# A change to a kernel

A Trainium2 kernel in raw Bass. Each change is traced through the code before it is run; then its result is given, and at the end why.

## The inputs

From the reference program:

~~~python
kernel_name = 'mk_gnn_preln_d4_gnn_r32_41ba97'
~~~

The reference program's inputs, by name, type and shape:

~~~text
x: float32 [3125, 128]
src: int32 [103125]
dst: int32 [103125]
edge_attr_64: float32 [103125, 64]
edge_type_100: int32 [103125]
L0_gnn_msg_w1: float32 [192, 128]
L0_gnn_msg_b1: float32 [128]
L0_gnn_msg_w2: float32 [128, 128]
L0_gnn_msg_b2: float32 [128]
L0_gnn_upd_w1: float32 [256, 128]
L0_gnn_upd_b1: float32 [128]
L0_gnn_upd_w2: float32 [128, 128]
L0_gnn_upd_b2: float32 [128]
L1_gnn_W: float32 [128, 128]
L1_gnn_attn: float32 [256]
L1_gnn_rel_emb: float32 [100, 1]
L2_gnn_W: float32 [128, 128]
L2_gnn_b: float32 [128]
L3_gnn_W_self: float32 [128, 128]
L3_gnn_b_self: float32 [128]
L3_gnn_W_neigh: float32 [128, 128]
L3_gnn_b_neigh: float32 [128]
~~~

## The kernel

This version passes the check below. Parts that the changes do not touch are left out, as marked.

~~~python
from contextlib import ExitStack
import concourse.bass as bass
from concourse import mybir
F32 = mybir.dt.float32
F16 = mybir.dt.float16
BF16 = mybir.dt.bfloat16
I32 = mybir.dt.int32
ALU = mybir.AluOpType
ACT = mybir.ActivationFunctionType
AX = mybir.AxisListType
ds = bass.ds
P = 128
D = 128
N = 3125
NT = -(-N // P)
NP = NT * P
# ... lines 17 to 38 left out
BANK = 512
CUTS = [(a, min(a + BANK, NP)) for a in range(0, NP, BANK)]
# ... lines 41 to 47 left out
class Chain:
    def __init__(self, eng, sem, count=None):
        self.eng, self.sem, self.value = eng, sem, [0] if count is None else count
    def __call__(self, ins):
        ins.then_inc(self.sem, 1)
        self.value[0] += 1
        self.eng.wait_ge(self.sem, self.value[0])
def build(nc, x, src, dst, ea, et, w1, b1, w2, b2, u1, c1, u2, c2,
# ... lines 56 to 60 left out
    with ExitStack() as top:
        def tsb(name, shape, dt=F32):
            return top.enter_context(nc.sbuf_tensor(name, shape, dt))
        def sem(name):
            return top.enter_context(nc.semaphore(name))
        X = tsb("X", [P, NT, D])
        H = tsb("H", [P, NT, D])
        HT = tsb("HT", [P, NP])
        ident = tsb("ident", [P, P])
        iota128 = tsb("iota128", [P, P])
        stats = tsb("stats", [P, NT, 6])
        mv = tsb("mv", [P, NT, 2])
        rstd = tsb("rstd", [P, NT])
        nbias = tsb("nbias", [P, NT])
        eps = tsb("eps", [P, 1])
        ones = tsb("ones", [P, P])
# ... lines 77 to 80 left out
        S = tsb("S", [P, NT + 1, D + 1])
        wl = {}
# ... lines 83 to 91 left out
        mid = ExitStack()
        def msb(name, shape, dt=F32):
            return mid.enter_context(nc.sbuf_tensor(name, shape, dt))
        tilei = msb("tilei", [1, 3, TT], I32)
        keep = msb("keep", [P, TT])
        PN = msb("PN", [P, NT + 1, 3, D], BF16)
        s_ln = {name: sem("ln_" + name) for name in ("stats", "root", "h", "turned", "copied", "chain")}
# ... lines 99 to 146 stand in the diff
            lo = sb("lo", [P, 2, EC])
            tile = sb("tile", [P, 2, EC])
            binf = sb("binf", [P, EC])
# ... lines 150 to 163 left out
            with ExitStack() as ctx:
# ... lines 165 to 168 left out
                def fb(name, shape, dt=F32):
                    return ctx.enter_context(nc.sbuf_tensor(name, shape, dt))
# ... lines 171 to 199 left out
                tp = ctx.enter_context(nc.psum_tensor("ln_tp0", [P, 2, BANK], F32))
# ... lines 201 to 205 left out
                s_ld = sem("p_weights")
                s_pd = sem("p_padding")
                s_z = sem("p_zero_row")
# ... lines 209 to 212 left out
                s_mm = sem("p_counted")
                s_hc = sem("p_counts_copied")
# ... lines 215 to 351 left out
                            nc.vector.tensor_copy(HT[:, 4 * g * P:(4 * g + k) * P], tp[:, g % 2, 0:k * P]).then_inc(s_ln["copied"], 1)
# ... lines 353 to 471 left out
                    nc.tensor.transpose(hist[:, 0, P:2 * P], wl["W1"][:], ident[:]).then_inc(s_w, 1)
# ... lines 473 to 558 left out
                def load(eng, i, b, h):
                    c0 = (i * 2 + h) * CH
                    eav = ea[0:(P - 1) * EC, :].rearrange("(p c) d -> p c d", c=EC)
                    eng.dma_start(ef[0:PW, b, h, :, :], eav[0:PW, ds(c0, CH), :]).then_inc(s_row[b][h], 16)
                    eng.dma_start(ef[PW:P - 1, b, h, :, :], eav[PW:P - 1, ds(c0, CH), :]).then_inc(s_row[b][h], 16)
# ... lines 564 to 598 left out
                    def turned(i, h, first):
                        n = i * 2 + h
                        if not first:
                            act.wait_ge(s_lk, n - 1)
                        act.wait_ge(s_tt, n + 1)
                        nc.scalar.activation(ohT[:, h, 0:3, :], tq[:, 0:3, :], ACT.Copy)
                        nc.scalar.activation(ohT[0:QP, h, 3, :], tq[0:QP, 3, :], ACT.Copy).then_inc(s_ot, 1)
# ... lines 606 to 813 left out
        with ExitStack() as ctx:
            def sb(name, shape, dt=F32):
                return ctx.enter_context(nc.sbuf_tensor(name, shape, dt))
# ... lines 817 to 857 left out
            def load(eng, m, r):
                eng.dma_start(rt[:, 2 * r:2 * r + 2, :, :].rearrange("p k j w -> p (k j) w"),
                              sv[ds(m, 1)].squeeze(0)).then_inc(s_rt[r], 16)
# ... lines 861 to 873 left out
                def step(i, k):
                    n = i * RING + k
                    rows = loads(nc, mybir.EngineType.SP, tilei[0:1, 2, ds(n * G, G)], DUMMY + SUMS * G - 1)
                    for j in range(G):
                        sp.wait_ge(s_acc, n * G + j + 1)
                        sp.dma_start(ar[:, ds(rows[j], P, NT), :].rearrange("a p c -> p a c"),
                                     acc[:, k % SUMS, j, :].rearrange("p (a c) -> p a c", a=2)).then_inc(s_w[k % SUMS], 16)
# ... lines 881 to 1005 left out
                def step(i, k, first):
                    one, two = not (first and k < 1), not (first and k < 2)
                    turn(i, k, first)
                    if one:
                        tiles(back(i, k, 1), back(i, k, 2) if two else None, first)
                    if two:
                        group_sums(*back(i, k, 2), first)
# ... lines 1013 to 1022 left out
            def _(dve):
# ... lines 1024 to 1103 left out
                add(LOOPS - 1, RING - 1, False)
                sums(LOOPS - 1, RING - 3, False, place(LOOPS - 1, RING - 3))
                for k in (RING - 2, RING - 1):
                    for j in range(G):
                        collect(LOOPS - 1, k, False, j)
                    sums(LOOPS - 1, k, False, place(LOOPS - 1, k))
        mid.close()
# ... lines 1111 to 1119 stand in the diff
            DG = lay.enter_context(nc.sbuf_tensor("DG", [P, NP], F32))
            R = 5
            assert NT % R == 0
            blocks = ExitStack()
            ab = blocks.enter_context(nc.sbuf_tensor("ab", [P, R, NT, P], F32))
            s_ab = [sem("m_load%d" % r) for r in range(R)]
            with ExitStack() as ctx:
                def sb(name, shape, dt=F32):
                    return ctx.enter_context(nc.sbuf_tensor(name, shape, dt))
                def pb(name, shape, dt=F32):
                    return ctx.enter_context(nc.psum_tensor(name, shape, dt))
# ... lines 1131 to 1138 left out
                tp = pb("u_tp", [P, 2, BANK])
                mm = pb("u_mm", [P, 2, BANK])
                po = pb("u_po", [P, 2, BANK])
                hp = pb("u_hp", [P, BANK])
                pss = pb("u_pss", [P, BANK // 2, 2])
                s_t = sem("u_sums_turned")
# ... lines 1145 to 1147 left out
                s_h = sem("u_hidden")
                s_y = sem("u_hidden_02")
                s_hc = sem("u_hidden_done")
                s_o = sem("u_out")
                s_x = sem("u_x")
                s_sq = sem("u_root")
                s_nb = sem("u_scales")
                s_nh = sem("u_nodes")
                s_nt = sem("u_nodes_turned")
                s_nc = sem("u_nodes_copied")
# ... lines 1158 to 1164 left out
                def tiles(c):
                    return range(4 * c, min(4 * c + 4, NT))
                @block.sync
                def _(sp):
                    for r in range(R):
                        sp.dma_start(ab[:, r, :, :], arv[0, r, :, :, :]).then_inc(s_ab[r], 16)
# ... lines 1171 to 1206 left out
                    def nodes(c):
                        if c >= 1:
                            pe.wait_ge(s_nc, c)
                        pe.wait_ge(s_nh, c + 1)
                        for t in tiles(c):
                            last = nc.tensor.transpose(hp[:, t % 4 * P:(t % 4 + 1) * P], H[:, t, :], ident[:])
                        last.then_inc(s_nt, 1)
# ... lines 1214 to 1240 left out
                def _(act):
# ... lines 1242 to 1256 left out
                    def root(c):
                        t = tiles(c)
                        act.wait_ge(s_x, c + 1)
                        act.wait_ge(s_ch, 2 * c + 2)
                        nc.scalar.activation(rstd[:, t[0]:t[0] + len(t)], mv[:, t[0]:t[0] + len(t), 1], ACT.Sqrt,
                                             bias=eps[:, 0:1]).then_inc(s_sq, 1)
                    def normal(c):
                        act.wait_ge(s_nb, c + 1)
                        for t in tiles(c):
                            last = nc.scalar.activation(H[:, t, :], X[:, t, :], ACT.Relu, bias=nbias[:, t:t + 1],
                                                        scale=rstd[:, t:t + 1])
# ... lines 1268 to 1281 left out
                def _(dve):
# ... lines 1283 to 1290 left out
                    def update(c):
# ... lines 1292 to 1294 left out
                        nc.vector.tensor_tensor(X[:, t[0]:t[0] + k, :], X[:, t[0]:t[0] + k, :],
                                                po[:, c % 2, 0:k * P].rearrange("p (t d) -> p t d", d=D), ALU.add).then_inc(s_x, 1)
                        dve.wait_ge(s_x, c + 1)
# ... lines 1298 to 1303 left out
                    def scale(c):
                        t = tiles(c)
                        a, b = t[0], t[0] + len(t)
                        dve.wait_ge(s_sq, c + 1)
                        nc.vector.reciprocal(rstd[:, a:b], rstd[:, a:b]).then_inc(s_rc, 1)
                        dve.wait_ge(s_rc, c + 1)
                        nc.vector.scalar_tensor_tensor(nbias[:, a:b], mv[:, a:b, 0], -1.0, rstd[:, a:b],
                                                       ALU.mult, ALU.mult).then_inc(s_nb, 1)
                    def copy(c):
                        a, b = CUTS[c]
                        dve.wait_ge(s_nt, c + 1)
                        nc.vector.tensor_copy(HT[:, a:b], hp[:, 0:b - a]).then_inc(s_nc, 1)
# ... lines 1316 to 1318 left out
                    for c in range(NC + 2):
                        if c + 1 < NC:
                            leaky(c + 1)
                        if c < NC:
                            update(c)
                        if 1 <= c < NC + 1:
                            scale(c - 1)
                        if c >= 2:
                            copy(c - 2)
                    dve.wait_ge(s_pe, 1)
                    nc.vector.tensor_copy(sd[:], pss[:, 0:NT, 1])
# ... lines 1330 to 1335 stand in the diff
                    dve.wait_ge(s_pe, 3)
                    link(nc.vector.tensor_scalar(mn[:, 0:1], hp[:, P:P + 1], -1.0, None, ALU.add))
                    nc.vector.tensor_scalar(ss[:, 2, :], ss[:, 0, :], mn[:, 0:1], None, ALU.subtract)
            with ExitStack() as ctx:
                un = ctx.enter_context(nc.sbuf_tensor("un", [P, NT, P], F32))
                MXv = MX[:].rearrange("p (q d) -> p q d", q=NT)
                BIG = 1e30
                s_ld = s_ab
                s_un = sem("m_where_no_edge")
                s_mx = sem("m_max")
                s_ago = sem("m_act_passed")
                block = ctx.enter_context(nc.Block())
                @block.sync
                def _(sp):
                    def load(s, r):
                        sp.dma_start(ab[:, r, :, :], arv[0, ds(s, 1), :, :, :].squeeze(0)).then_inc(s_ld[r], 16)
                    with sp.Fori(1, NT // R) as i:
                        for r in range(R):
                            sp.wait_ge(s_un, ((i - 1) * R + r) * 2 + 2)
                            load(i * R + r, r)
                @block.scalar
                def _(act):
                    def step(i, first):
                        for r in range(R):
                            s = i * R + r
                            act.wait_ge(s_ld[r], i * 16 + 16)
                            for h, (a, b) in enumerate(HALF):
                                if not (first and r == 0):
                                    act.wait_ge(s_mx, s * 2 + h - 1)
                                act.sem_inc(s_ago, 1)
                                nc.scalar.activation(un[:, a:b, :], ab[:, r, a:b, :], ACT.Relu, bias=ss[:, 2, ds(s, 1)],
                                                     scale=-BIG).then_inc(s_un, 1)
# ... lines 1368 to 1372 left out
                    def step(s, first):
                        for h, (a, b) in enumerate(HALF):
                            dve.wait_ge(s_un, s * 2 + h + 1)
                            if not first:
                                dve.wait_ge(s_mx, s * 2 + h - 1)
                            nc.vector.scalar_tensor_tensor(MXv[:, a:b, :], un[:, a:b, :], ss[:, 2, ds(s, 1)], MXv[:, a:b, :],
                                                           ALU.subtract, ALU.min).then_inc(s_mx, 1)
# ... lines 1380 to 1384 left out
            DN = lay.enter_context(nc.sbuf_tensor("DN", [P, 2, BANK], F32))
            with ExitStack() as ctx:
# ... lines 1387 to 1389 left out
                tp = ctx.enter_context(nc.psum_tensor("x_tp", [P, 2, BANK], F32))
                pr = ctx.enter_context(nc.psum_tensor("x_pr", [2 * NT, BANK], F32))
                s_t = sem("x_turned")
# ... lines 1393 to 1412 left out
                def _(dve):
                    link = Chain(dve, s_chain, chained)
                    for c, (a, b) in enumerate(CUTS):
                        dve.wait_ge(s_t, c + 1)
# ... lines 1417 to 1419 left out
                    dve.wait_ge(s_r, len(CUTS))
# ... lines 1421 to 1431 left out
                    nc.vector.tensor_scalar(dinv[:, 2, :], DEG[:], 1.0, None, ALU.add).then_inc(s_rd, 1)
# ... lines 1433 to 1435 left out
                def _(act):
                    act.wait_ge(s_rd, 1)
                    nc.scalar.activation(dinv[:, 1, :], dinv[:, 2, :], ACT.Sqrt).then_inc(s_a, 1)
                @block.sync
                def _(sp):
                    sp.dma_start(bbc[:], bb2.partition_broadcast(P)).then_inc(s_l, 16)
                    sp.wait_ge(s_l, 16)
                    sp.wait_ge(s_mc, 1)
                    sp.dma_start(nodes_row.rearrange("a (t p) -> (a t) p", p=P), dT[:]).then_inc(s_b, 16)
                    sp.wait_ge(s_b, 16)
                    sp.dma_start(RB[:].rearrange("p a n -> p (a n)"),
# ... lines 1447 to 1604 stand in the diff
        NSG = NT // SG
        assert NT % SG == 0
        PIECE = [(c, g) for c in range(NC) for g in range(NSG)] * 2
        s_gld = [sem("g_load%d" % r) for r in range(SLOTS)]
        s_gpc = sem("g_pieces_used")
# ... lines 1610 to 1616 left out
        def gsb(name, shape, dt=F32):
            return gat.enter_context(nc.sbuf_tensor(name, shape, dt))
        ab = gsb("gab", [P, SLOTS, SG, BANK])
        hw = gsb("ghw", [P, NT, D])
        self_ = gsb("g_own", [P, NT, D])
        AG = gsb("g_sums", [P, 2, BANK])
        def tiles(c):
            return range(4 * c, min(4 * c + 4, NT))
        def load_piece(sp, m):
            c, g = PIECE[m]
            a, b = CUTS[c]
            sp.dma_start(ab[:, m % SLOTS, :, 0:b - a],
                         arv[0, g * SG:(g + 1) * SG, :, a // P:b // P, :].rearrange("s p q c -> p s (q c)")).then_inc(s_gld[m % SLOTS], 16)
        def gather_chunk(pe, num, turn, c, between):
# ... lines 1631 to 1634 left out
            for s in range(NT):
                m = n * NSG + s // SG
                if s % SG == 0:
                    pe.wait_ge(s_gld[m % SLOTS], 16 * (m // SLOTS + 1))
# ... lines 1639 to 1642 left out
                if s % SG == SG - 1:
                    last.then_inc(s_gpc, 1)
# ... lines 1645 to 1655 left out
        def copy_sums(act, num, turn, c):
            a, b = CUTS[c]
            n = turn * NC + c
            act.wait_ge(s_gpc, (n + 1) * NSG)
            if c >= 2:
                act.wait_ge(s_gt, n - 1)
            nc.scalar.activation(AG[:, c % 2, 0:b - a], num[:, c % 2, 0:b - a], ACT.Copy).then_inc(s_ga, 1)
        def weigh(pe, zp, turn, c, w):
            n = turn * NC + c
            if c >= 2:
                pe.wait_ge(s_gw, n - 1)
            for t in tiles(c):
# ... lines 1668 to 1677 stand in the diff
            def pb(name, shape, dt=F32):
                return ctx.enter_context(nc.psum_tensor(name, shape, dt))
            Z = sb("c_z", [P, 2, BANK])
            Q = sb("c_q", [P, 2, BANK])
            V = sb("c_v", [P, 2, BANK])
            zp = pb("c_zp", [P, 2, BANK])
            num = pb("c_num", [P, 2, BANK])
            tn = pb("c_tn", [P, 2, BANK])
# ... lines 1686 to 1709 stand in the diff
                    last.then_inc(s_nt, 1)
                for c in range(NC):
                    weigh(pe, zp, 0, c, "W2")
                for c in range(NC):
# ... lines 1714 to 1716 left out
                    if c >= 2:
                        between[14] = lambda c=c: nodes(c - 2)
                    gather_chunk(pe, num, 0, c, between)
# ... lines 1720 to 1723 left out
            def _(act):
                def stationary(c):
                    act.wait_ge(s_gz, c + 1)
                    for t in tiles(c):
                        last = nc.scalar.activation(hw[:, t, :], zp[:, c % 2, t % 4 * P:(t % 4 + 1) * P], ACT.Copy,
                                                    scale=dinv[:, 0, t:t + 1])
                    last.then_inc(s_gw, 1)
                def exp(c):
                    w = CUTS[c][1] - CUTS[c][0]
                    act.wait_ge(s_zm, c + 1)
# ... lines 1734 to 1743 stand in the diff
                    last.then_inc(s_nh, 1)
                for c in range(NC):
                    stationary(c)
                for c in range(NC):
                    copy_sums(act, num, 0, c)
                    exp(c)
                    nodes(c)
            @block.vector
            def _(dve):
# ... lines 1753 to 1759 left out
                def mish(c):
# ... lines 1761 to 1772 left out
                    dve.wait_ge(s_e, c + 1)
                    link(nc.vector.scalar_tensor_tensor(q, q, 2.0, q, ALU.add, ALU.mult))
                    link(nc.vector.tensor_scalar(v, q, 2.0, None, ALU.add))
                    nc.vector.reciprocal(v, v)
                    link(nc.vector.tensor_tensor(z, z, q, ALU.mult))
                    link(nc.vector.tensor_tensor(z, z, v, ALU.mult))
                    xs = X[:, t0:t0 + k, :].rearrange("p t d -> p (t d)")
                    nc.vector.tensor_tensor(xs, xs, z, ALU.add).then_inc(s_gx, 1)
                    dve.wait_ge(s_gx, c + 1)
                    for u in tiles(c):
                        last = nc.vector.bn_stats(stats[:, u, :], X[:, u, :])
                    link(last)
# ... lines 1785 to 1797 stand in the diff
                for c in range(NC):
                    mish(c)
                    if c >= 1:
                        nodes(c - 1)
                nodes(NC - 1)
        with ExitStack() as ctx:
            def sb(name, shape, dt=F32):
                return ctx.enter_context(nc.sbuf_tensor(name, shape, dt))
            def pb(name, shape, dt=F32):
                return ctx.enter_context(nc.psum_tensor(name, shape, dt))
            Z = sb("Z3", [P, 2, BANK])
            zp = pb("f_zp", [P, 2, BANK])
            num = pb("f_num", [P, 2, BANK])
# ... lines 1811 to 1817 left out
            def _(sp):
                for m in range(NC * NSG + SLOTS, 2 * NC * NSG):
                    sp.wait_ge(s_gpc, m - SLOTS + 1)
                    load_piece(sp, m)
                for c in range(NC):
                    sp.wait_ge(s_gx, NC + c + 1)
                    a, b = CUTS[c]
                    if c < NC - 1:
                        sp.dma_start(out[a:b, :].rearrange("(t p) d -> p t d", p=P), X[:, a // P:b // P, :]).then_inc(s_out, 16)
                    else:
                        sp.dma_start(out[a:N, :], X[0:NR, NT - 1, :]).then_inc(s_out, 16)
# ... lines 1829 to 1852 left out
            def _(act):
                for c in range(NC):
                    act.wait_ge(s_gz, NC + c + 1)
                    k = len(tiles(c))
                    nc.scalar.activation(hw[:, 4 * c:4 * c + k, :].rearrange("p t d -> p (t d)"), zp[:, c % 2, 0:k * P],
                                         ACT.Copy).then_inc(s_gw, 1)
                for c in range(NC):
                    copy_sums(act, num, 1, c)
# ... lines 1861 to 1905 left out
~~~

## The check

Each version is built for the chip and then run in the instruction-level simulator with its race detector on. The run must end, and the outputs must be finite and agree with the reference within bounds. A version can fail by a data race, a semaphore race, a deadlock, NaN or inf, wrong values, a read of memory that it has not written, or a refusal by the build. The simulator fills memory that was never written with NaN and refuses most reads of bytes that still belong to an earlier tile. The race detector takes semaphore waits and drains, with what follows from them, as order. Queue order serves between TensorE's matmuls and transposes, except in the row-tile case below; on another engine it does not order a compute instruction's write after an earlier compute instruction's read, whatever the distance. It also counts as data races, when nothing orders them, two engines on one PSUM bank and 32-partition quadrant, reads included; two matmuls from different row tiles of one tiling mode into one bank and quadrant; and two Pool instructions in which different Q7 cores both read or both write the same 16 partitions, the cores being counted from each operand's start partition. A wait on an engine's compute instruction covers its earlier compute instructions. Most reads of SBUF or PSUM bytes last written under another tensor's name are refused, padding included.

## Change 1, to the kernel above

~~~diff
--- before.py
+++ after.py
@@ -99,48 +99,6 @@
         s_chain = sem("dve_chain")
         chained = [0]
         NQ = -(-NT // 4)
-        def layernorm(r, ahead=None):
-            with ExitStack() as ctx:
-                tp = ctx.enter_context(nc.psum_tensor("ln_tp%d" % r, [P, 2, BANK], F32))
-                block = ctx.enter_context(nc.Block())
-                if ahead:
-                    @block.sync
-                    def _(sp):
-                        ahead(sp)
-                @block.vector
-                def _(dve):
-                    link = Chain(dve, s_ln["chain"], [2 * r])
-                    for t in range(NT):
-                        last = nc.vector.bn_stats(stats[:, t, :], X[:, t, :])
-                    link(last)
-                    for t in range(NT):
-                        last = nc.vector.bn_aggr(mv[:, t, :], stats[:, t, :])
-                    last.then_inc(s_ln["stats"], 1)
-                    dve.wait_ge(s_ln["root"], r + 1)
-                    link(nc.vector.reciprocal(rstd[:], rstd[:]))
-                    nc.vector.scalar_tensor_tensor(nbias[:], mv[:, :, 0], -1.0, rstd[:],
-                                                   ALU.mult, ALU.mult).then_inc(s_ln["stats"], 1)
-                    for g in range(NQ):
-                        k = min(4, NT - 4 * g)
-                        dve.wait_ge(s_ln["turned"], r * NQ + g + 1)
-                        nc.vector.tensor_copy(HT[:, 4 * g * P:(4 * g + k) * P], tp[:, g % 2, 0:k * P]).then_inc(s_ln["copied"], 1)
-                @block.scalar
-                def _(act):
-                    act.wait_ge(s_ln["stats"], 2 * r + 1)
-                    nc.scalar.activation(rstd[:], mv[:, :, 1], ACT.Sqrt, bias=eps[:, 0:1]).then_inc(s_ln["root"], 1)
-                    act.wait_ge(s_ln["stats"], 2 * r + 2)
-                    for t in range(NT):
-                        nc.scalar.activation(H[:, t, :], X[:, t, :], ACT.Relu, bias=nbias[:, t:t + 1],
-                                             scale=rstd[:, t:t + 1]).then_inc(s_ln["h"], 1)
-                @block.tensor
-                def _(pe):
-                    for t in range(NT):
-                        pe.wait_ge(s_ln["h"], r * NT + t + 1)
-                        if t % 4 == 0 and t >= 8:
-                            pe.wait_ge(s_ln["copied"], r * NQ + t // 4 - 1)
-                        last = nc.tensor.transpose(tp[:, t // 4 % 2, (t % 4) * P:(t % 4 + 1) * P], H[:, t, :], ident[:])
-                        if t % 4 == 3 or t == NT - 1:
-                            last.then_inc(s_ln["turned"], 1)
         with ExitStack() as srt:
             def sb(name, shape, dt=F32):
                 return srt.enter_context(nc.sbuf_tensor(name, shape, dt))
@@ -1111,9 +1069,8 @@
         arv = ar.rearrange("a (s p q) c -> a s p q c", p=P, q=NT)
         HALF = [(0, 12), (12, NT)]
         assert HALF[0][1] * P % BANK == 0
-        PIECES = [[(a, b) for a, b in CUTS if lo_ * P <= a < hi_ * P] for lo_, hi_ in HALF]
         with ExitStack() as lay:
-            ss = lay.enter_context(nc.sbuf_tensor("ss", [P, 4, NT], F32))
+            ss = lay.enter_context(nc.sbuf_tensor("ss", [P, 5, NT], F32))
             sd = lay.enter_context(nc.sbuf_tensor("sd", [P, NT], F32))
             mn = lay.enter_context(nc.sbuf_tensor("mn", [P, 2], F32))
             MX = lay.enter_context(nc.sbuf_tensor("MX", [P, NP], F32))
@@ -1330,6 +1287,7 @@
                     link(nc.vector.tensor_copy(ss[:, 0, :], pss[:, 0:NT, 0]))
                     nc.vector.tensor_scalar(ss[:, 1, :], ss[:, 0, :], 0.01, None, ALU.mult)
                     nc.vector.tensor_scalar(ss[:, 3, :], ss[:, 0, :], 0.99, None, ALU.mult)
+                    nc.vector.tensor_scalar(ss[:, 4, :], ss[:, 0, :], -0.01, None, ALU.mult)
                     nc.vector.tensor_reduce(m1[:], ss[:, 0, :], AX.X, ALU.min).then_inc(s_dv, 1)
                     dve.wait_ge(s_pe, 2)
                     nc.vector.tensor_reduce(m2[:], hp[0:1, 0:P], AX.X, ALU.min).then_inc(s_dv, 1)
@@ -1447,158 +1405,273 @@
                                  nodes_row.rearrange("a n -> (a n)").partition_broadcast(P)).then_inc(s_b, 16)
                     sp.wait_ge(s_b, 32)
             with ExitStack() as ctx:
-                arb = ctx.enter_context(nc.sbuf_tensor("arb", [P, 2, NT, P], F32))
-                ex = ctx.enter_context(nc.sbuf_tensor("ex", [P, 2, 13, P], F32))
-                rx = ctx.enter_context(nc.sbuf_tensor("rx", [P, NT, P], F32))
-                hw = ctx.enter_context(nc.sbuf_tensor("hw", [P, D], F32))
-                tmp2 = ctx.enter_context(nc.sbuf_tensor("tmp2", [P, NT, P], F32))
+                def sb(name, shape, dt=F32):
+                    return ctx.enter_context(nc.sbuf_tensor(name, shape, dt))
+                LOADS = 3
+                DT = 4
+                ROWT = [b - a - DT for a, b in HALF]
                 NB = len(CUTS)
+                DIAG = (NB, 0)
+                DROW = ((NB - 1, P), (1, 0))
+                RW = 3 * P
+                STEPS = [(h, s) for h in range(2) for s in range(NT)]
+                GROUPS = [[c for c, (a, b) in enumerate(CUTS) if lo_ * P <= a < hi_ * P] for lo_, hi_ in HALF]
+                arb = sb("arb", [P, LOADS, 2, 13, P])
+                ex = sb("ex", [P, 3, 13, P])
+                rx = sb("rx", [P, 2, 13, P])
+                tmp2 = sb("tmp2", [P, 2, max(ROWT), P])
+                H2 = sb("H2", [P, HALF[0][1], D])
+                zb = sb("zb", [1, BANK])
+                dgm = sb("dgm", [P, DT, P])
+                dens = sb("dens", [P, NT])
+                rden = sb("rden", [P, NT])
                 num = ctx.enter_context(nc.psum_tensor("num", [P, NB + 1, BANK], F32))
-                zb = ctx.enter_context(nc.sbuf_tensor("zb", [1, BANK], F32))
-                DENS = [[(0, NB, 0, 0, 512), (32, NB, 0, 512, 1024), (64, NB, 0, 1024, 1536)],
-                        [(96, NB, 0, 1536, 2048), (0, NB - 1, P, 2048, 2432), (32, NB - 1, P, 2432, 2816),
-                         (64, NB - 1, P, 2816, NP)]]
                 RBv = RB[:].rearrange("p a (q d) -> p a q d", q=NT)
-                s_ld = [sem("w_load_a"), sem("w_load_b")]
+                s_ld = [sem("w_load%d" % r) for r in range(LOADS)]
                 s_t = sem("w_exponents")
-                s_e = sem("w_exp")
-                s_ax = sem("w_edge_weights")
-                s_rx = sem("w_relation_weights")
+                s_e = sem("w_capped_exp_diagonal")
+                s_wt = sem("w_edge_and_relation_weights")
+                s_dg = sem("w_diagonal_products")
                 s_mm = sem("w_products")
-                s_w = sem("w_stationary")
                 s_z = sem("w_zero")
-                s_ago = sem("w_act_passed")
-                blk = ExitStack()
-                block = blk.enter_context(nc.Block())
+                s_ev = sem("q_sums_copied")
+                s_dn = sem("q_rows_copied")
+                s_tr = sem("q_rows_turned")
+                s_dc = sem("q_denominators")
+                s_o = sem("q_out")
+                s_x = sem("q_x")
+                s_st = sem("n_moments")
+                s_sq = sem("n_root")
+                s_nb = sem("n_scales")
+                s_h = sem("n_nodes")
+                s_ht = sem("n_nodes_turned")
+                s_hc = sem("n_nodes_copied")
+                block = ctx.enter_context(nc.Block())
+                def tiles(c):
+                    return range(4 * c, min(4 * c + 4, NT))
+                def shared(c):
+                    return num[:, NB if c % 2 == 0 else 2, :]
+                def nodes2(t):
+                    return H2[:, t, :] if t < HALF[0][1] else H[:, t, :]
                 @block.sync
                 def _(sp):
-                    def load(s, h):
+                    for k, (h, s) in enumerate(STEPS):
                         a, b = HALF[h]
-                        sp.dma_start(arb[:, :, a:b, :].rearrange("p a q d -> p a (q d)"),
-                                     arv[:, ds(s, 1), :, a:b, :].squeeze(1).rearrange("a p q c -> p a (q c)")).then_inc(s_ld[h], 16)
-                    load(0, 0)
-                    load(0, 1)
-                    with sp.Fori(1, NT) as s:
-                        for h in range(2):
-                            sp.wait_ge(s_ax, s * 2 + h - 1)
-                            sp.wait_ge(s_rx, s * 2 + h - 1)
-                            load(s, h)
+                        if k >= LOADS:
+                            sp.wait_ge(s_wt, 2 * (k - LOADS) + 2)
+                            sp.wait_ge(s_dg, k - LOADS + 1)
+                        sp.dma_start(arb[:, k % LOADS, :, 0:b - a, :].rearrange("p a q d -> p a (q d)"),
+                                     arv[:, s, :, a:b, :].rearrange("a p q c -> p a (q c)")).then_inc(s_ld[k % LOADS], 16)
                 @block.scalar
                 def _(act):
-                    def exp(s, h):
+                    def exp(k):
+                        h, s = STEPS[k]
+                        n, r = HALF[h][1] - HALF[h][0], ROWT[h]
+                        e = ex[:, k % 3, :, :]
+                        act.wait_ge(s_t, k + 1)
+                        nc.scalar.activation(e[:, r:n, :], e[:, r:n, :], ACT.Relu, bias=ss[:, 4, s:s + 1],
+                                             scale=-1.0).then_inc(s_e, 1)
+                        nc.scalar.activation(e[:, 0:r, :], e[:, 0:r, :], ACT.Exp, bias=ss[:, 1, s:s + 1]).then_inc(s_e, 1)
+                        act.wait_ge(s_e, 3 * k + 2)
+                        nc.scalar.activation(e[:, r:n, :], e[:, r:n, :], ACT.Exp, scale=-1.0).then_inc(s_e, 1)
+                    def evacuate(h):
+                        act.wait_ge(s_mm, NT * (h + 1))
+                        for c in GROUPS[h]:
+                            a, b = CUTS[c]
+                            nc.scalar.activation(DG[:, a:b], num[:, c, 0:b - a], ACT.Copy).then_inc(s_ev, 1)
+                    def root(h):
                         a, b = HALF[h]
-                        act.wait_ge(s_t, s * 2 + h + 1)
-                        act.sem_inc(s_ago, 1)
-                        nc.scalar.activation(ex[:, h, 0:b - a, :], ex[:, h, 0:b - a, :], ACT.Exp,
-                                             bias=ss[:, 1, ds(s, 1)]).then_inc(s_e, 1)
-                    def step(s, first):
-                        exp(s, 0)
-                        if not first:
-                            act.wait_ge(s_mm, s * 2)
-                        act.sem_inc(s_ago, 1)
-                        nc.scalar.activation(hw[:], H[:, ds(s, 1), :].squeeze(1), ACT.Copy).then_inc(s_w, 1)
-                        exp(s, 1)
-                    step(0, True)
-                    with act.Fori(1, NT) as s:
-                        step(s, False)
-                @block.vector
-                def _(dve):
-                    nc.vector.memset(zb[:], 0.0).then_inc(s_z, 1)
-                    def exponent(s, h, first):
-                        a, b = HALF[h]
-                        if not first:
-                            dve.wait_ge(s_rx, s * 2 + h - 1)
-                        nc.vector.scalar_tensor_tensor(ex[:, h, 0:b - a, :], RBv[:, 0, a:b, :], ss[:, 3, ds(s, 1)],
-                                                       RBv[:, 1, a:b, :], ALU.add, ALU.max).then_inc(s_t, 1)
-                    def step(s, first, final):
-                        for h, (a, b) in enumerate(HALF):
-                            if h == 0:
-                                exponent(s, 1, first)
-                            elif not final:
-                                exponent(s + 1, 0, False)
-                            e = ex[:, h, 0:b - a, :]
-                            dve.wait_ge(s_e, s * 2 + h + 1)
-                            dve.wait_ge(s_ld[h], s * 16 + 16)
-                            if not first:
-                                dve.wait_ge(s_mm, s * 2 + h - 1)
-                            nc.vector.scalar_tensor_tensor(tmp2[:, a:b, :], e, 2.0, arb[:, 0, a:b, :], ALU.min,
-                                                           ALU.mult).then_inc(s_ax, 1)
-                            nc.vector.scalar_tensor_tensor(rx[:, a:b, :], e, 2.0, arb[:, 1, a:b, :], ALU.min,
-                                                           ALU.mult).then_inc(s_rx, 1)
-                    exponent(0, 0, True)
-                    step(0, True, False)
-                    with dve.Fori(1, NT - 1) as s:
-                        step(s, False, False)
-                    step(NT - 1, False, True)
-                @block.tensor
-                def _(pe):
-                    pe.wait_ge(s_z, 1)
-                    for bank in (NB - 1, NB):
-                        nc.tensor.matmul(num[:, bank, :], ones[0:1, :], zb[:], start=True, stop=False, skip_group_check=True)
-                    def step(s, first, final):
-                        pe.wait_ge(s_w, s + 1)
-                        for h in range(2):
-                            pe.wait_ge(s_ax, s * 2 + h + 1)
-                            for p, bank, o, a, b in DENS[h]:
-                                nc.tensor.matmul(num[p:p + 1, bank, o:o + b - a], ones[:, 0:1],
-                                                 tmp2[:].rearrange("p q d -> p (q d)")[:, a:b],
-                                                 start=False, stop=final, skip_group_check=True)
-                            pe.wait_ge(s_rx, s * 2 + h + 1)
-                            for a, b in PIECES[h]:
-                                last = nc.tensor.matmul(num[:, a // BANK, 0:b - a], hw[:],
-                                                        rx[:].rearrange("p q d -> p (q d)")[:, a:b],
-                                                        start=first and a // BANK < NB - 1, stop=final, skip_group_check=True)
-                            last.then_inc(s_mm, 1)
-                    step(0, True, False)
-                    with pe.Fori(1, NT - 1) as s:
-                        step(s, False, False)
-                    step(NT - 1, False, True)
-                blk.close()
-                with nc.Block() as block:
-                    @block.vector
-                    def _(dve):
-                        nc.vector.tensor_copy(DN[:, 0, :], num[:, NB - 1, :])
-                        for c, (a, b) in enumerate(CUTS[0::2]):
-                            nc.vector.tensor_copy(DG[:, a:b], num[:, 2 * c, 0:b - a])
-                    @block.scalar
-                    def _(act):
-                        nc.scalar.activation(DN[:, 1, :], num[:, NB, :], ACT.Copy)
-                        for c, (a, b) in enumerate(CUTS[1::2]):
-                            nc.scalar.activation(DG[:, a:b], num[:, 2 * c + 1, 0:b - a], ACT.Copy)
-            with ExitStack() as ctx:
-                pden = ctx.enter_context(nc.psum_tensor("q_den", [P, 4, BANK], F32))
-                dens = ctx.enter_context(nc.sbuf_tensor("dens", [P, NT], F32))
-                po = ctx.enter_context(nc.psum_tensor("q_po", [P, 2, BANK], F32))
-                rden = ctx.enter_context(nc.sbuf_tensor("rden", [P, NT], F32))
-                s_d = sem("q_denominators")
-                s_o = sem("q_out")
-                s_x = sem("q_x")
-                block = ctx.enter_context(nc.Block())
-                @block.tensor
-                def _(pe):
-                    for t in range(NT):
-                        g, bank, o = (t // 4, 1, t % 4 * P) if t < 16 else ((t - 16) // 3, 0, P + (t - 16) % 3 * P)
-                        last = nc.tensor.matmul(pden[:, g, t:t + 1], DN[32 * g:32 * g + 1, bank, o:o + P],
-                                                ones[32 * g:32 * g + 1, 0:1], start=True, stop=True)
-                        if t in (15, NT - 1):
-                            last.then_inc(s_d, 1)
-                    for t in range(NT):
-                        if t >= 2:
-                            pe.wait_ge(s_x, t - 1)
-                        nc.tensor.matmul(po[:, t % 2, 0:D], DG[:, t * P:(t + 1) * P], wl["W1"][:], start=True, stop=True).then_inc(s_o, 1)
+                        act.wait_ge(s_st, h + 1)
+                        nc.scalar.activation(rstd[:, a:b], mv[:, a:b, 1], ACT.Sqrt, bias=eps[:, 0:1]).then_inc(s_sq, 1)
+                    def nodes(c):
+                        act.wait_ge(s_nb, 1 if c in GROUPS[0] else 2)
+                        for t in tiles(c):
+                            last = nc.scalar.activation(nodes2(t), X[:, t, :], ACT.Relu, bias=nbias[:, t:t + 1],
+                                                        scale=rstd[:, t:t + 1])
+                        last.then_inc(s_h, 1)
+                    def turned(c):
+                        a, b = CUTS[c]
+                        act.wait_ge(s_ht, c + 1)
+                        nc.scalar.activation(HT[:, a:b], shared(c)[:, 0:b - a], ACT.Copy).then_inc(s_hc, 1)
+                    for k in range(len(STEPS)):
+                        exp(k)
+                        if k == NT + 1:
+                            evacuate(0)
+                        if k == NT + 12:
+                            root(0)
+                        if k in (NT + 15, NT + 16, NT + 17):
+                            nodes(k - NT - 15)
+                        if k in (NT + 18, NT + 19, NT + 20):
+                            turned(k - NT - 18)
+                    evacuate(1)
+                    root(1)
+                    for c in GROUPS[1]:
+                        nodes(c)
                 @block.vector
                 def _(dve):
                     link = Chain(dve, s_chain, chained)
-                    dve.wait_ge(s_d, 2)
-                    for a, b, g in [(4 * g, 4 * g + 4, g) for g in range(4)] + [(16 + 3 * g, 19 + 3 * g, g) for g in range(3)]:
-                        last = nc.vector.tensor_copy(dens[:, a:b], pden[:, g, a:b])
-                    link(last)
-                    link(nc.vector.tensor_scalar(rden[:], dens[:], 1e-30, None, ALU.max))
-                    link(nc.vector.reciprocal(rden[:], rden[:]))
-                    for t in range(NT):
-                        dve.wait_ge(s_o, t + 1)
-                        nc.vector.scalar_tensor_tensor(X[:, t, :], po[:, t % 2, 0:D], rden[:, t:t + 1], X[:, t, :],
-                                                       ALU.mult, ALU.add).then_inc(s_x, 1)
+                    def exponent(k):
+                        h, s = STEPS[k]
+                        a, b = HALF[h]
+                        if k >= 3:
+                            dve.wait_ge(s_mm, k - 2)
+                        nc.vector.scalar_tensor_tensor(ex[:, k % 3, 0:b - a, :], RBv[:, 0, a:b, :], ss[:, 3, s:s + 1],
+                                                       RBv[:, 1, a:b, :], ALU.add, ALU.max).then_inc(s_t, 1)
+                    def weights(k):
+                        h, s = STEPS[k]
+                        n, r = HALF[h][1] - HALF[h][0], ROWT[h]
+                        dve.wait_ge(s_e, 3 * k + 2)
+                        dve.wait_ge(s_ld[k % LOADS], 16 * (k // LOADS + 1))
+                        if k >= 2:
+                            dve.wait_ge(s_mm, k - 1)
+                        nc.vector.scalar_tensor_tensor(tmp2[:, k % 2, 0:r, :], ex[:, k % 3, 0:r, :], 2.0, arb[:, k % LOADS, 0, 0:r, :],
+                                                       ALU.min, ALU.mult).then_inc(s_wt, 1)
+                        dve.wait_ge(s_e, 3 * k + 3)
+                        nc.vector.scalar_tensor_tensor(rx[:, k % 2, 0:n, :], ex[:, k % 3, 0:n, :], 2.0, arb[:, k % LOADS, 1, 0:n, :],
+                                                       ALU.min, ALU.mult).then_inc(s_wt, 1)
+                    def diagonals(h):
+                        a, b = HALF[h]
+                        bank, o = DROW[h]
+                        dve.wait_ge(s_mm, NT * (h + 1))
+                        nc.vector.tensor_copy(DN[:, h, 0:RW], num[:, bank, o:o + RW]).then_inc(s_dn, 1)
+                        link(nc.vector.tensor_tensor(dgm[:], num[:, DIAG[h], :].rearrange("p (q d) -> p q d", d=P),
+                                                     ident[:].unsqueeze(1).to_broadcast([P, DT, P]), ALU.mult))
+                        link(nc.vector.tensor_reduce(dens[:, b - DT:b], dgm[:], AX.X, ALU.add))
+                    def denominators(h):
+                        a, b = HALF[h]
+                        dve.wait_ge(s_tr, h + 1)
+                        for g in range(-(-ROWT[h] // 3)):
+                            n = min(3, ROWT[h] - 3 * g)
+                            last = nc.vector.tensor_copy(dens[:, a + 3 * g:a + 3 * g + n],
+                                                         num[:, 2, 0:n * P].rearrange("p (q d) -> p q d", d=P)[:, :, 32 * g])
+                        link(last)
+                        link(nc.vector.tensor_scalar(rden[:, a:b], dens[:, a:b], 1e-30, None, ALU.max))
+                        nc.vector.reciprocal(rden[:, a:b], rden[:, a:b]).then_inc(s_dc, 1)
+                        dve.wait_ge(s_dc, h + 1)
+                    def update(c):
+                        dve.wait_ge(s_o, c + 1)
+                        for t in tiles(c):
+                            last = nc.vector.scalar_tensor_tensor(X[:, t, :], shared(c)[:, t % 4 * P:(t % 4 + 1) * P], rden[:, t:t + 1],
+                                                                  X[:, t, :], ALU.mult, ALU.add)
+                        last.then_inc(s_x, 1)
+                        dve.wait_ge(s_x, c + 1)
+                        for t in tiles(c):
+                            last = nc.vector.bn_stats(stats[:, t, :], X[:, t, :])
+                        link(last)
+                    def moments(h):
+                        for t in range(*HALF[h]):
+                            last = nc.vector.bn_aggr(mv[:, t, :], stats[:, t, :])
+                        last.then_inc(s_st, 1)
+                    def scales(h):
+                        a, b = HALF[h]
+                        dve.wait_ge(s_sq, h + 1)
+                        link(nc.vector.reciprocal(rstd[:, a:b], rstd[:, a:b]))
+                        nc.vector.scalar_tensor_tensor(nbias[:, a:b], mv[:, a:b, 0], -1.0, rstd[:, a:b],
+                                                       ALU.mult, ALU.mult).then_inc(s_nb, 1)
+                    nc.vector.memset(zb[:], 0.0).then_inc(s_z, 1)
+                    exponent(0)
+                    for k in range(len(STEPS)):
+                        if k + 1 < len(STEPS):
+                            exponent(k + 1)
+                        weights(k)
+                        if k == NT + 3:
+                            diagonals(0)
+                        if k == NT + 5:
+                            denominators(0)
+                        if k == NT + 8:
+                            update(0)
+                        if k == NT + 9:
+                            update(1)
+                        if k == NT + 11:
+                            update(2)
+                            moments(0)
+                        if k == NT + 14:
+                            scales(0)
+                    diagonals(1)
+                    denominators(1)
+                    for c in GROUPS[1]:
+                        update(c)
+                    moments(1)
+                    scales(1)
+                    for c in GROUPS[1]:
+                        a, b = CUTS[c]
+                        dve.wait_ge(s_ht, c + 1)
+                        nc.vector.tensor_copy(HT[:, a:b], shared(c)[:, 0:b - a]).then_inc(s_hc, 1)
+                @block.tensor
+                def _(pe):
+                    def clear(bank):
+                        nc.tensor.matmul(num[:, bank, :], ones[0:1, :], zb[:], start=True, stop=False, skip_group_check=True)
+                    def products(k):
+                        h, s = STEPS[k]
+                        a, b = HALF[h]
+                        n, r = b - a, ROWT[h]
+                        final = s == NT - 1
+                        pe.wait_ge(s_e, 3 * k + 3)
+                        pe.wait_ge(s_ld[k % LOADS], 16 * (k // LOADS + 1))
+                        for j in range(DT):
+                            last = nc.tensor.matmul(num[:, DIAG[h], j * P:(j + 1) * P], ex[:, k % 3, r + j, :], arb[:, k % LOADS, 0, r + j, :],
+                                                    start=False, stop=final, skip_group_check=True)
+                        last.then_inc(s_dg, 1)
+                        bank, o = DROW[h]
+                        pe.wait_ge(s_wt, 2 * k + 1)
+                        flat = tmp2[:, k % 2, :, :].rearrange("p q d -> p (q d)")
+                        for g in range(-(-r // 3)):
+                            w = min(RW, r * P - g * RW)
+                            nc.tensor.matmul(num[32 * g:32 * g + 1, bank, o:o + w], ones[:, 0:1], flat[:, g * RW:g * RW + w],
+                                             start=False, stop=final, skip_group_check=True)
+                        pe.wait_ge(s_wt, 2 * k + 2)
+                        flat = rx[:, k % 2, :, :].rearrange("p q d -> p (q d)")
+                        for c in GROUPS[h]:
+                            ca, cb = CUTS[c]
+                            last = nc.tensor.matmul(num[:, c, 0:cb - ca], H[:, s, :], flat[:, ca - a * P:cb - a * P],
+                                                    start=(s == 0 and c < NB - 1), stop=final, skip_group_check=True)
+                        last.then_inc(s_mm, 1)
+                    def turn_rows(h):
+                        pe.wait_ge(s_dn, h + 1)
+                        pe.wait_ge(s_ev, len(GROUPS[0]))
+                        if h == 1:
+                            pe.wait_ge(s_hc, len(GROUPS[0]))
+                        for j in range(3):
+                            last = nc.tensor.transpose(num[:, 2, j * P:(j + 1) * P], DN[:, h, j * P:(j + 1) * P], ident[:])
+                        last.then_inc(s_tr, 1)
+                    def out_products(c):
+                        pe.wait_ge(s_dc, 1 if c in GROUPS[0] else 2)
+                        pe.wait_ge(s_ev, c + 1)
+                        if c >= 2:
+                            pe.wait_ge(s_x, c - 1)
+                        for t in tiles(c):
+                            last = nc.tensor.matmul(shared(c)[:, t % 4 * P:(t % 4 + 1) * P], DG[:, t * P:(t + 1) * P], wl["W1"][:],
+                                                    start=True, stop=True)
+                        last.then_inc(s_o, 1)
+                    def turn_nodes(c):
+                        pe.wait_ge(s_h, c + 1)
+                        if c >= 2:
+                            pe.wait_ge(s_hc, c - 1)
+                        for t in tiles(c):
+                            last = nc.tensor.transpose(shared(c)[:, t % 4 * P:(t % 4 + 1) * P], nodes2(t), ident[:])
+                        last.then_inc(s_ht, 1)
+                    pe.wait_ge(s_z, 1)
+                    clear(NB)
+                    clear(NB - 1)
+                    for k in range(len(STEPS)):
+                        if k == NT:
+                            pe.wait_ge(s_ev, 2)
+                            clear(0)
+                            clear(1)
+                        products(k)
+                        if k == NT + 4:
+                            turn_rows(0)
+                        if k in (NT + 6, NT + 7):
+                            out_products(k - NT - 6)
+                        if k == NT + 9:
+                            out_products(2)
+                        if k in (NT + 17, NT + 18, NT + 19):
+                            turn_nodes(k - NT - 17)
+                    turn_rows(1)
+                    for c in GROUPS[1]:
+                        out_products(c)
+                    for c in GROUPS[1]:
+                        turn_nodes(c)
         SG = 5
         SLOTS = 5
         NC = len(CUTS)
@@ -1668,10 +1741,6 @@
                 o = t % 4 * P
                 last = nc.tensor.matmul(zp[:, c % 2, o:o + P], HT[:, t * P:(t + 1) * P], wl[w][:], start=True, stop=True)
             last.then_inc(s_gz, 1)
-        def first_loads(sp):
-            for m in range(SLOTS):
-                load_piece(sp, m)
-        layernorm(1, first_loads)
         with ExitStack() as ctx:
             def sb(name, shape, dt=F32):
                 return ctx.enter_context(nc.sbuf_tensor(name, shape, dt))
@@ -1686,24 +1755,23 @@
             hp = pb("c_hp", [P, 2, BANK])
             s_zm = sem("c_clamped")
             s_e = sem("c_exp")
-            s_mv = sem("c_moments")
-            s_sq = sem("c_root")
-            s_nb = sem("c_scales")
-            s_nh = sem("c_nodes")
-            s_nt = sem("c_nodes_turned")
-            s_nc = sem("c_nodes_copied")
+            s_mv = s_st
+            s_nh = s_h
+            s_nt = s_ht
+            s_nc = s_hc
             block = ctx.enter_context(nc.Block())
             @block.sync
             def _(sp):
-                for m in range(SLOTS, NC * NSG + SLOTS):
-                    sp.wait_ge(s_gpc, m - SLOTS + 1)
+                for m in range(NC * NSG + SLOTS):
+                    if m >= SLOTS:
+                        sp.wait_ge(s_gpc, m - SLOTS + 1)
                     load_piece(sp, m)
             @block.tensor
             def _(pe):
                 def nodes(c):
-                    pe.wait_ge(s_nh, c + 1)
+                    pe.wait_ge(s_nh, NC + c + 1)
                     if c >= 2:
-                        pe.wait_ge(s_nc, c - 1)
+                        pe.wait_ge(s_nc, NC + c - 1)
                     for t in tiles(c):
                         o = t % 4 * P
                         last = nc.tensor.transpose(hp[:, c % 2, o:o + P], H[:, t, :], ident[:])
@@ -1734,10 +1802,10 @@
                     nc.scalar.activation(Q[:, c % 2, 0:w], Q[:, c % 2, 0:w], ACT.Exp).then_inc(s_e, 1)
                 def nodes(c):
                     t = tiles(c)
-                    act.wait_ge(s_mv, c + 1)
+                    act.wait_ge(s_mv, 2 + c + 1)
                     nc.scalar.activation(rstd[:, t[0]:t[0] + len(t)], mv[:, t[0]:t[0] + len(t), 1], ACT.Sqrt,
                                          bias=eps[:, 0:1]).then_inc(s_sq, 1)
-                    act.wait_ge(s_nb, c + 1)
+                    act.wait_ge(s_nb, 2 + c + 1)
                     for u in t:
                         last = nc.scalar.activation(H[:, u, :], X[:, u, :], ACT.Relu, bias=nbias[:, u:u + 1],
                                                     scale=rstd[:, u:u + 1])
@@ -1785,13 +1853,13 @@
                     for u in tiles(c):
                         last = nc.vector.bn_aggr(mv[:, u, :], stats[:, u, :])
                     last.then_inc(s_mv, 1)
-                    dve.wait_ge(s_sq, c + 1)
+                    dve.wait_ge(s_sq, 2 + c + 1)
                     link(nc.vector.reciprocal(rstd[:, t0:t0 + k], rstd[:, t0:t0 + k]))
                     nc.vector.scalar_tensor_tensor(nbias[:, t0:t0 + k], mv[:, t0:t0 + k, 0], -1.0, rstd[:, t0:t0 + k],
                                                    ALU.mult, ALU.mult).then_inc(s_nb, 1)
                 def nodes(c):
                     a, b = CUTS[c]
-                    dve.wait_ge(s_nt, c + 1)
+                    dve.wait_ge(s_nt, NC + c + 1)
                     nc.vector.tensor_copy(HT[:, a:b], hp[:, c % 2, 0:b - a]).then_inc(s_nc, 1)
                 for c in range(NC):
                     self_terms(c)
~~~

### Trace

1. Hunks in order.
- Removes `layernorm` with its waits on `s_ln` and PSUM `ln_tp1`.
- Removes `PIECES`; `ss` grows to 5 rows.
- Adds a DVE write `ss[:, 4, :] = -0.01*ss[:, 0, :]`.
- Merges the attention, evacuation, output and layernorm blocks into one, 50 steps `(h, s)`; `arb` 3 slots, `ex` 3, `rx`/`tmp2` 2; new `H2`, `dgm`; all 8 banks of `num`; new semaphores.
- Removes `first_loads` and the `layernorm(1, ...)` call.
- The next block reuses `s_st`, `s_h`, `s_ht`, `s_hc`, `s_sq`, `s_nb` with offsets; SP loads from m=0.

2. Constants. NT=25, NB=7, ROWT=[8, 9], GROUPS=[[0,1,2],[3,4,5,6]], DIAG=(7, 0), DROW=((6,128),(1,0)), RW=384; chunk 6 is 128 wide. `shared(c)` is bank 7 for even c, bank 2 for odd c.

3. `ss[:, 4]`. Its read of row 0 follows `link(...)`. It precedes the `tensor_reduce` that increments `s_dv`, and its reader sits blocks later. Closed.

4. SBUF. New block per partition: arb 39936, ex 19968, rx 13312, tmp2 9216, H2 6144, zb 2048, dgm 2048, dens and rden 200: 92872 bytes against 64768 before. `RB`, `wl` and others are declared in lines left out; the total cannot be formed.

5. `ex` ring. `exponent(k)` writes slot k%3 after `s_mm >= k-2`, so products(k-3) is done; that waited `s_wt >= 2(k-3)+2` and `s_e >= 3(k-3)+3`. In `exp(k)` the third activation waits `s_e >= 3k+2`, covering the Relu. `weights(k)` waits 3k+2 for columns 0:r and 3k+3 for 0:n. k=0: 2, 3; k=49: 149, 150. Counts match three increments a step.

6. `arb`, `tmp2`, `rx`. Load k=3 waits `s_wt >= 2`, `s_dg >= 1`: both readers of slot 0. Load 49 waits 94 and 47. `s_ld[k%3] >= 16*(k//3+1)` has one DMA in flight per slot. `weights(k)` waits `s_mm >= k-1`, freeing slot k%2. Sound.

7. Values. On diagonal tiles e = max(RB0+0.99ss, RB1); exp(-relu(-0.01ss - e)) = min(1, exp(e+0.01ss)). The 2.0 cap of the old code differs only if the exponent exceeds 0 where an edge exists; `RB` is defined in lines left out. The diagonal of ex^T·arb gives the column sums over the source, matching the old row matmul. Denominator for tile a+3g+j, node d: bank element [32g, j*128+d], after transpose at [d, j*128+32g], which `[:, :, 32*g]` reads. h=0: g=2 has n=2, total 8; h=1: 9. Indices agree.

8. PSUM accumulation. `clear(7)`, `clear(6)` use start=True over 128 partitions and all columns, so later start=False writes add to zero. Bank 6 columns 0:128 stay zero until chunk 6 accumulates with `start=False`. `clear(0)`, `clear(1)` wait `s_ev >= 2`, ACT's copies of banks 0, 1. The Trainium skill, "PSUM — Partial Sum Buffer", states that first_mm clears bits and not data, so the four start=True matmuls in `shared(c)` keep each other's results. `clear` uses `ones[0:1, :]`, a one-row contraction; all these matmuls start at row 0, the same row tile.

9. Does a deadlock arise at k=25? PE waits `s_ev >= 2`; ACT runs evacuate(0) after exp(26), which needs exponent(26), waiting `s_mm >= 24`: met. exponent(27) waits `s_mm >= 25`: met by products(24). ACT then waits `s_mm >= 25`. It proceeds.

10. Bank 6 in the second half. The same page states that any two engines on one bank and quadrant collide, disjoint columns included. `diagonals(0)`, at k=28 after weights(28), holds `dve.wait_ge(s_mm, NT * (h + 1))` = 25, then `tensor_copy(DN[:, h, 0:RW], num[:, bank, o:o + RW])` on bank 6, all 128 partitions. For h=1 every products(k) ends with the chunk-6 matmul `num[:, 6, 0:128]`, 128 partitions, carrying `s_mm`. What orders the copy against these? Before it, DVE has waited in weights(28) for `s_mm >= 27` and in exponent(29) for `s_mm >= 27`: products 0..26 only. products(27) and products(28) need `s_wt >= 56`, `58`, both incremented before the copy, and nothing else from DVE. DVE does not wait for them; they do not wait on `s_dn`, which PE first checks in turn_rows(0) after products(29). The bank-6 matmul of products(29) is ordered after the copy through `s_wt >= 59`. So the bank-6 matmuls of products(27) and products(28) are unordered with DVE's read of bank 6. The columns differ (0:128 against 128:512), but the check counts bank and quadrant. The lack of order holds on every schedule; weights(28) even releases products(28) at the moment the copy issues.

11. Bank 7. The `dgm` read at k=28 is after `s_mm >= 25`; next PE write is out_products(0), after `s_dc >= 1`. Closed. Bank 2: turn_rows(0) waits `s_ev >= 3`; denominators(0) waits `s_tr`; out_products(1) waits `s_dc`. out_products(2) waits `s_x >= 1`. turn_nodes(0) waits `s_h >= 1`, which follows `s_nb`, after update(2). turn_nodes(2) waits `s_hc >= 1`. These hold.

12. Tail. `diagonals(1)` reads banks 1 and 0, ACT's evacuate(1) banks 3 to 6, both after `s_mm >= 50`: disjoint. turn_rows(1) waits `s_hc >= 3`. out_products(3) writes bank 2 after `s_dc >= 2`; out_products(4) writes bank 7 after `s_x >= 3`, with turned(2) covered by the earlier `s_hc >= 3`. `turn_rows` reads `DN[:, h, 0:384]`, written under `s_dn`. `dgm` rewrite follows the linked reduce. `s_hc` passes from ACT to DVE increments: DVE's first follows `s_ht >= 4`, after PE saw `s_hc >= 3`. No ambiguity.

13. `H`. Tiles 0 to 11 go to `H2` while products still read `H[:, s, :]`; tiles 12 to 24 are written after evacuate(1) waited `s_mm >= 50`. Safe.

14. Reused semaphores. End counts: `s_st` 2, `s_sq` 2, `s_nb` 2, `s_h` 7, `s_ht` 7, `s_hc` 7, matching offsets 2 and NC=7. The names `s_sq`, `s_nb` still bind the new semaphores. The reads in `self_terms` are in lines left out.

15. Weighing. One fault follows from printed lines: step 10, DVE reading bank 6 while TensorE writes bank 6 in products(27) and (28), with no semaphore between them. No deadlock, semaphore race or unwritten read comes earlier; the space total is unknown and supports no refusal. The forecast is a data race as a PSUM bank conflict near step k=28.

Verdict before the run: it fails with a data race (chance of passing: 7 in 100).

### Result

The version failed with a data race.

~~~text
PsumBankConflict: PSUM bank conflict (core 0): PE WRITE(num) and the earlier DVE READ(num) both use PSUM bank 6, partitions 0-31, and nothing orders them: the earlier instruction is DVE instruction #6297 and engine PE is only synchronized with DVE instructions through #6293.
Prior Instruction I-9433 : DVE TensorCopy wait:S[w_products]>=25 out=[dt.float32@DN_set:[[1024, 128], [1, 384]]] in=[dt.float32@num_set+3200:[[4096, 128], [1, 384]]]  update:S[q_rows_copied]++1
Current Instruction I-10142 :  PE Matmult out=[dt.float32@num_set+3072:[[4096, 128], [1, 128]]] in=[dt.float32@rx_set+3200:[[3328, 128], [1, 128]], dt.float32@H_set+256:[[3200, 128], [1, 128]]] start_tensor_calc=False stop_tensor_calc=False tile_size=(128, 128) tile_position=(0, 0)  update:S[w_products]++1
  Fi
~~~

## Trying a fix

Step 10 found this fault: the DVE copy waiting for `w_products` >= 25 reads bank 6 at +3200, while the PE Matmult with H_set+256 (s = 2, so k = 27) writes bank 6 at +3072. A repair needs a PE wait on `s_dn` before chunk 6, and a copy reachable without products(25).

~~~diff
--- before.py
+++ after.py
@@ -1575,5 +1575,5 @@
                             exponent(k + 1)
                         weights(k)
-                        if k == NT + 3:
+                        if k == NT + 1:
                             diagonals(0)
                         if k == NT + 5:
@@ -1657,4 +1657,5 @@
                         if k == NT:
                             pe.wait_ge(s_ev, 2)
+                            pe.wait_ge(s_dn, 1)
                             clear(0)
                             clear(1)
~~~

PE now writes bank 6 for chunk 6 only after the copy. No cycle arises: before diagonals(0) at k=26, DVE needs at most `s_mm` >= 25, and exp(26) precedes evacuate(0) on ACT. Bank 7 is also read after that count and is not rewritten before out_products(0). No tensor grows. The remaining risk is a later fault, likely in left-out lines of the following blocks or in the values, that the first race hid. Chance of passing: 84 in 100.

The patched version passed the check.

The run confirms that the race is gone, with no deadlock and values within bounds; the patched version was not run on a chip. The patch cures the fault. Of the matmuls into bank 6 the copy could overlap only those of products(27) and products(28) in the failing version, since DVE had waited for products(0) to products(26) before it and that of products(29) comes behind `s_wt` >= 59; now it is ordered before all of products(25) to products(49), so that overlap is given up, and `clear(0)` and `clear(1)` wait as well, though only the chunk-6 matmul needs it: the wait could stand right before that matmul. Neither hunk was tested alone. "A repair needs a PE wait on `s_dn`" is too narrow: a wait on another semaphore that the copy, or a DVE compute instruction after it, raises would order the pair as well, if it closes no cycle. So would the other direction: with the copy left at k=28, a DVE wait for `s_mm` >= 29 before it would put products(27) and products(28) first, and the bank-6 matmul of products(29) already follows the copy (not run). That way needs neither a PE wait nor an earlier copy.

## Why change 1 failed

The rule comes from the check and from the Trainium skill, "PSUM — Partial Sum Buffer": two engines may not use one bank and quadrant at once, disjoint columns included. Before the change, `DN` was filled in a separate block after `blk.close()`, when no matmul on `num` was left.

On a chip the copy would be harmed whenever the two overlap: that page reports `PSUM_COLLISION` and mostly wrong reads (not run).

The trace in hindsight. Step 10 decided it: it named the copy and `products(27)` with correct counts (27, 56, 58, 59). Its second unordered writer, `products(28)`, is the same fault, though the message does not name it; the patched version orders it too.

Step 4 is false in "against 64768 before": the old block held 25600+13312+12800+512+12800+2048 = 67072 bytes. Its 92872 is right.

Steps 4, 7 and 14 rested on left-out lines (`RB`, `wl`, `self_terms`). The failing version was built and run, which settles space. The patched version changes neither that arithmetic nor those offsets, and its pass supports the values in the simulator.

To carry over. When an evacuation moves inside a running matmul loop, list for each PSUM bank and quadrant it reads every matmul in the loop that may be unfinished or still to come there, whatever the columns. Each such matmul must be ordered before or after the read; one wait can order several of them.
